# A change to a kernel

A Trainium2 kernel in raw Bass. Each change is traced through the code before it is run; then its result is given, and at the end why.

## The inputs

From the reference program:

~~~python
kernel_name = 'mk_perceiver_d1_seqx_r8_88a35f'
~~~

The reference program's inputs, by name, type and shape:

~~~text
x: float32 [16, 64, 256]
ctx_2048: float32 [16, 128, 256]
itok_BxS_0_1023: int32 [16, 64]
L0_xattn_W_kvc: float32 [256, 64]
L0_xattn_W_dq: float32 [256, 96]
L0_xattn_W_uq: float32 [96, 2048]
L0_xattn_W_qr: float32 [96, 1024]
L0_xattn_W_uk: float32 [64, 2048]
L0_xattn_W_kr: float32 [64, 64]
L0_xattn_W_uv: float32 [64, 2048]
L0_xattn_W_o: float32 [2048, 256]
L0_attn_W_qkv: float32 [768, 256]
L0_attn_b_qkv: float32 [768]
L0_attn_W_out: float32 [256, 256]
L0_attn_b_out: float32 [256]
L0_ffn_router_w: float32 [256, 64]
L0_ffn_router_bias: float32 [64]
L0_ffn_wg: float32 [64, 256, 64]
L0_ffn_wu: float32 [64, 256, 64]
L0_ffn_wd: float32 [64, 64, 256]
L0_ffn_swg: float32 [2, 256, 256]
L0_ffn_swu: float32 [2, 256, 256]
L0_ffn_swd: float32 [2, 256, 256]
~~~

## The kernel

This version passes the check below. Parts that the changes do not touch are left out, as marked.

~~~python
from contextlib import ExitStack
import concourse.bass as bass
from concourse import mybir
ALU = mybir.AluOpType
ACT = mybir.ActivationFunctionType
F32 = mybir.dt.float32
BF16 = mybir.dt.bfloat16
I32 = mybir.dt.int32
U32 = mybir.dt.uint32
AX = mybir.AxisListType
P = 128
NB, LQ, D = 16, 64, 256
LK = 128
N = NB * LQ
NT = N // P
BT = P // LQ
DC = D // P
H, HD = 16, 128
# ... lines 19 to 22 left out
HPAIR = H // 2
SD = D // H
ASCALE = float(SD ** -0.5)
NEG = -1e30
EPS = 1e-5
E, F, TOPK = 64, 64, 4
NSH, HS = 2, 256
CAP = P
SLOTS = N * TOPK
NBLK = (SLOTS + E * (CAP - 1)) // CAP
QB = 4
QBUF = 4
NQ = -(-NBLK // (QB * QBUF)) * QBUF
# ... lines 36 to 50 stand in the diff
    with stack:
        def sb(name, shape, dt=F32):
            return stack.enter_context(nc.sbuf_tensor(name, shape, dt))
        def sem(name):
            return stack.enter_context(nc.semaphore(name))
        x_sb = sb("x_sb", [P, NT, D])
        ctx_sb = sb("ctx_sb", [P, BT, D])
# ... lines 58 to 66 left out
        bv_sb = sb("bv_sb", [P, D])
        bout_sb = sb("bout_sb", [P, D])
        rw_sb = sb("rw_sb", [P, DC, E])
        rb_sb = sb("rb_sb", [P, E])
# ... lines 71 to 76 left out
        big = sb("big", [P, 8192 + H * HD])
        flat_g = big[:, 0:8192]
# ... lines 79 to 87 left out
        uvo_sb = sb("uvo_sb", [P, H // 4, 2, D])
        w_qkvT = sb("w_qkvT", [P, DC, 3 * D])
        w_outT = sb("w_outT", [P, 2, D])
        neg_mask = sb("neg_mask", [P, NT, LK], BF16)
        key_iota = sb("key_iota", [P, LK])
# ... lines 93 to 102 stand in the diff
        qcT = sb("qcT", [QC, P])
        KK = sb("KK", [P, BT, LK])
        kr_a = sb("kr_a", [P, BT * LK])
        kr_b = sb("kr_b", [P, BT * LK])
# ... lines 107 to 110 left out
        xp = sb("xp", [P, BT, HPAIR, LK])
# ... lines 112 to 114 left out
        an = sb("an", [P, D])
# ... lines 116 to 119 left out
        qbd = sb("qbd", [P, BT, DC, P // SD, LQ])
        a_max = sb("a_max", [P, BT, HPAIR])
        a_rec = sb("a_rec", [P, BT, HPAIR])
        ap = sb("ap", [P, HPAIR, BT, LQ])
        apT = sb("apT", [P, HPAIR, P])
        aON = sb("aON", [P, BT, HPAIR, SD])
# ... lines 126 to 139 stand in the diff
        hidT = sb("hidT", [P, 2, 512])
        GW = 512 * DC
        shared = big[:, 0:3 * GW]
# ... lines 143 to 145 left out
        slot_f = sb("slot_f", [P, TOPK, NT])
        slot_u = sb("slot_u", [P, TOPK, NT], U32)
        gate_j = sb("gate_j", [P, TOPK, NT])
        cnt_i = sb("cnt_i", [P, 2, E], I32)
        cnt_f = sb("cnt_f", [P, 3, E])
# ... lines 151 to 153 left out
        w_blk = big[:, 3 * GW:3 * GW + QBUF * QB * WROW].rearrange("p (k j n) -> p k j n", k=QBUF, j=QB)
# ... lines 155 to 158 left out
        chosen_b = sb("chosen_b", [P, NT, E], BF16)
        ZW = 2048
        zeros = big[:, 3 * GW:3 * GW + ZW]
        x_blk = [QT_flat[:, 1024:2048], xpT_flat[:, 0:1024], xpT_flat[:, 1024:2048],
                 ON[:, :, :, :].rearrange("p a b c -> p (a b c)")]
# ... lines 164 to 180 stand in the diff
        got = [sem(f"got{k}") for k in range(GB)]
        ld_x, ld_ctx, ld_w1, ld_w2, ld_small, ld_late, st_out = (sem(n) for n in (
            "ld_x", "ld_ctx", "ld_w1", "ld_w2", "ld_small", "ld_late", "st_out"))
        zeroed, consts, masks, mask_step = (sem(n) for n in ("zeroed", "consts", "masks", "mask_step"))
        su_pe, su_ev = sem("su_pe"), sem("su_ev")
        names = """x_stat x_aggr x_veps x_rstd x_norm x_nT_pe x_nT x_ctxT_pe x_ctxT x_kvT_pe x_kvT
            x_qcT_pe x_qcT x_kr_pe x_krb x_kr x_kvn_pe x_kvn x_q_pe x_q x_qr_pe x_sin0 x_sin1 x_qn0 x_qn1 x_qt_pe0 x_qt_pe1 x_qt_pe2 x_qt_pe3 x_qt0 x_qt1 x_qt2 x_qt3
            x_s0_pe x_s1_pe x_mx0 x_mx1 x_sub0 x_sub1 x_exp0 x_exp1
            x_pl0_pe x_ph0_pe x_pl1_pe x_ph1_pe x_pl0 x_ph0 x_pl1 x_ph1
            x_o0_pe x_o1_pe x_rec0 x_rec1 x_on0 x_on1 x_ot0_pe x_ot1_pe x_ot0 x_ot1 x_y_pe x_res
# ... lines 191 to 197 stand in the diff
        def done(eng, name, t):
            if isinstance(t, int) and t < 0:
                return
            eng.wait_ge(S[name], t + 1)
        ZEROS = NBLK * CAP * D // P // ZW
        def g_not_first(g):
            return not isinstance(g, int) or g >= QBUF
# ... lines 205 to 212 left out
        def form_uvo(g):
            bk = bank(5 + g % 3)
            return ([(bk[(j // 2) * KVC:(j // 2 + 1) * KVC, (j % 2) * D:(j % 2 + 1) * D],
                      st_kuvT[:, 1, 4 * g + j, :], w_o_sb[:, 4 * g + j, :]) for j in range(4)],
# ... lines 217 to 235 stand in the diff
            for g in range(QBUF):
                step(g, g, 0)
            with eng.Fori(1, NQ // QBUF - 1) as i:
                for k in range(QBUF):
                    step(QBUF * i + k, k, i)
            for g in range(NQ - QBUF, NQ):
                step(g, g % QBUF, g // QBUF)
        def shared_hidden(eng, ops, u):
# ... lines 244 to 247 left out
            ops.tensor_tensor(hid[:, k, :], silu[:, k, :], bank(2 + k), ALU.mult).then_inc(S["f_hid"], 1)
        def shared_result(eng, ops, u):
            done(eng, "f_y_pe", u)
            done(eng, "f_acc", u - 1)
            ops.tensor_tensor(x_sb[:, u, :], x_sb[:, u, :], bank(6)[:, 0:D],
                              ALU.add).then_inc(S["f_acc"], 1)
        @block.sync
        def _(sp):
            sp.dma_start(ctx_sb[:, :, :], ctxr[0]).then_inc(ld_ctx, 16)
            sp.dma_start(st_uqT, w_uqT).then_inc(ld_w1, 16)
            sp.dma_start(st_kuvT[:, 0, :, :], w_ukuvT[:, 0, :, :]).then_inc(ld_w1, 16)
            sp.dma_start(w_qr_sb[:, :], w_qr).then_inc(ld_w1, 16)
            sp.dma_start(st_kuvT[:, 1, :, :], w_ukuvT[:, 1, :, :]).then_inc(ld_late, 16)
            sp.dma_start(w_o_sb, w_o.rearrange("(h p) d -> p h d", p=HD)).then_inc(ld_late, 16)
            sp.dma_start(w_qkvT[:, :, :], w_qkv_T).then_inc(ld_late, 16)
            sp.dma_start(w_outT[:, :, :], w_out_T).then_inc(ld_late, 16)
            sp.dma_start(bqk_sb[:, :], b_qk).then_inc(ld_late, 16)
            sp.dma_start(bv_sb[:, :], b_v.rearrange("(o d) -> o d", o=1).to_broadcast([P, D])).then_inc(ld_late, 16)
            sp.dma_start(bout_sb[:, :], b_out.rearrange("(o d) -> o d", o=1).to_broadcast([P, D])).then_inc(ld_late, 16)
            sp.dma_start(x_sb[:, 1:, :], xr[:, 1:, :]).then_inc(ld_late, 16)
            sp.dma_start(rb_sb[:, :], router_b.rearrange("(o e) -> o e", o=1).to_broadcast([P, E])).then_inc(ld_r, 16)
            sp.dma_start(rw_sb[:, :, :], router_w.rearrange("(p c) e -> p c e", c=DC)).then_inc(ld_r, 16)
            with sp.Fori(1, NT) as t:
                done(sp, "x_ctxT_pe", t - 1)
                sp.dma_start(ctx_sb[:, :, :], ctxr[t]).then_inc(ld_ctx, 16)
            sp.wait_ge(su_ev, SETUP)
            gate, up, down = halves(shared)
            for dst, src in ((gate, swg), (up, swu)):
                sp.dma_start(dst.rearrange("p (s n) -> p s n", s=NSH),
                             src.rearrange("s (p c) h -> p s (c h)", c=DC)).then_inc(ld_shared, 16)
            sp.dma_start(down, swd.rearrange("s (n p) d -> p (s n) d", p=P)).then_inc(ld_shared, 16)
            sp.wait_ge(su_ev, SETUP + 1)
            xs_flat = xs.rearrange("(p r) d -> p (r d)", p=P)
            for n in range(ZEROS):
                sp.dma_start(xs_flat[:, n * ZW:(n + 1) * ZW], zeros).then_inc(zero_done, 16)
            picks = [sp.alloc_register(f"expert{j}") for j in range(QB)]
            def load_tokens(g, k):
                if g_not_first(g):
                    done(sp, "q_xT_pe", g - QBUF)
                sp.dma_start(x_blk[k].rearrange("p (j d) -> p j d", j=QB),
                             xs.rearrange("(g j p) d -> g p j d", j=QB, p=P)[g]).then_inc(ld_tok[k], 16)
# ... lines 289 to 294 stand in the diff
                    sp.dma_start(w_blk[:, k, j, :], w_exp[bass.ds(e, 1), :, :].rearrange("o p n -> p (o n)")).then_inc(ld_exp[k], 16)
                if not (isinstance(g, int) and g == NQ - 1):
                    if isinstance(g, int) and g == 0:
                        sp.wait_ge(scattered, 16 * TOPK * NT)
                        load_tokens(0, 0)
                    load_tokens(g + 1, (k + 1) % QBUF)
            sp.wait_ge(zero_done, 16 * ZEROS)
            sp.wait_ge(eid_ready, 1)
            run_quads(sp, load_quad)
            for t in range(NT):
                done(sp, "combined", TOPK * t + TOPK - 1)
                sp.dma_start(outr[:, t, :], x_sb[:, t, :]).then_inc(st_out, 16)
            sp.wait_ge(st_out, 16 * NT)
        @block.gpsimd
        def _(pool):
# ... lines 310 to 314 left out
            g.memset(half_neg[:, :], -0.5).then_inc(zeroed, 1)
# ... lines 316 to 319 left out
            g.iota(e_iota[:, :], pattern=[[1, E]], base=0, channel_multiplier=0,
# ... lines 321 to 343 left out
            def x_rstd(t):
                done(pool, "x_veps", t)
                g.tensor_tensor(rstd[:, 0, 1:2], rstd[:, 0, 0:1], half_neg[:, :], ALU.pow).then_inc(S["x_rstd"], 1)
            def x_qn(t):
                done(pool, "x_sin0", t)
                hh = H // 2
                g.tensor_tensor(QN[:, 0:hh, KVC:], QN[:, 0:hh, KVC:], rt_b[:, 0:hh, :], ALU.add).then_inc(S["x_qn0"], 1)
            def a_rstd(t):
                done(pool, "a_veps", t)
                g.tensor_tensor(rstd[:, 1, 1:2], rstd[:, 1, 0:1], half_neg[:, :], ALU.pow).then_inc(S["a_rstd"], 1)
            def a_qbd(t):
                done(pool, "a_q", t)
                done(pool, "a_s_pe", t - 1)
                for b in range(BT):
                    for c in range(DC):
                        last = g.tensor_tensor(
                            qbd[:, b, c, :, :],
                            qT[:, c, b * LQ:(b + 1) * LQ].unsqueeze(1).to_broadcast([P, P // SD, LQ]),
                            head_of[:, :].unsqueeze(2).to_broadcast([P, P // SD, LQ]), ALU.mult)
                        last.then_inc(S["a_qbd"], 1)
            def a_resb(t):
                done(pool, "x_res", t)
                done(pool, "a_stat", t)
                done(pool, "a_norm", t)
# ... lines 368 to 378 stand in the diff
                for j in range(TOPK):
                    g.indirect_dma_start(
                        out=xs, out_offset=bass.IndirectOffsetOnAxis(ap=slot_u[:, j, t:t + 1], axis=0),
                        in_=x3[:, t, :], in_offset=None).then_inc(scattered, 16)
            def store_quad(gq, k, _):
# ... lines 384 to 389 left out
            for n in range(TOPK * NT):
                t, j = divmod(n, TOPK)
# ... lines 392 to 396 left out
        def _(dve):
            v = nc.vector
            def turned_key_weights():
                dve.wait_ge(ld_w2, 48)
                v.tensor_scalar(w_kr_rot[:, 0:HALF], w_kr_sb[:, HALF:R], -1.0, None, ALU.mult).then_inc(masks, 1)
                v.tensor_copy(w_kr_rot[:, HALF:R], w_kr_sb[:, 0:HALF]).then_inc(masks, 1)
            def band_masks():
# ... lines 404 to 407 left out
                dist = xp[:, 0, :, :].rearrange("p h k -> p (h k)").rearrange("p (t k) -> p t k", t=NT)
                dist2 = rt_b[:, :, :].rearrange("p h r -> p (h r)").rearrange("p (t k) -> p t k", t=NT)
                v.tensor_tensor(dist, key_iota[:, :].unsqueeze(1).to_broadcast([P, NT, LK]),
                                seg_f[:, :].unsqueeze(2).to_broadcast([P, NT, LK]), ALU.subtract).then_inc(masks, 1)
                dve.wait_ge(masks, 4)
                v.tensor_scalar(dist2, dist, 0.0, NEG, ALU.is_gt, ALU.mult).then_inc(masks, 1)
                v.tensor_scalar(dist, dist, float(-LOOKBACK), NEG, ALU.is_lt, ALU.mult).then_inc(masks, 1)
                dve.wait_ge(masks, 6)
                v.tensor_tensor(neg_mask[:, :, :], dist, dist2, ALU.add).then_inc(masks, 1)
                dve.wait_ge(masks, 7)
            def keep(n, formed):
                _, dst, src = formed
                dve.wait_ge(su_pe, n + 1)
                v.tensor_copy(dst, src).then_inc(su_ev, 1)
            def s_uvo(g):
                keep(4 + g, form_uvo(g))
                if g == 3:
                    v.memset(zeros, 0.0).then_inc(su_ev, 1)
            def norm_stats(t, k, pre, before):
                if before:
                    done(dve, before, t)
                elif isinstance(t, int):
                    dve.wait_ge(*((ld_x, 16) if t == 0 else (ld_late, 16 * LATE)))
                v.memset(held[:, :], 0.0)
                v.bn_stats(stats[:, k, :], x_sb[:, t, :]).then_inc(S[pre + "_stat"], 1)
                done(dve, pre + "_stat", t)
                v.memset(held[:, :], 0.0)
                v.bn_aggr(mv[:, k, :], stats[:, k, :]).then_inc(S[pre + "_aggr"], 1)
                done(dve, pre + "_aggr", t)
                v.tensor_scalar(rstd[:, k, 0:1], mv[:, k, 1:2], EPS, None, ALU.add).then_inc(S[pre + "_veps"], 1)
            def norm_apply(t, k, pre, dst, reader):
                done(dve, pre + "_rstd", t)
                done(dve, reader, t - 1)
                v.tensor_scalar(dst[:, :], x_sb[:, t, :], mv[:, k, 0:1], rstd[:, k, 1:2],
                                ALU.subtract, ALU.mult).then_inc(S[pre + "_norm"], 1)
# ... lines 443 to 455 left out
            def x_kr(t):
# ... lines 457 to 460 left out
                v.tensor_tensor(kr_b[KVC:P, :], bank(0)[KVC:P, BT * LK:2 * BT * LK], rope_k_sb[KVC:P, 1, :], ALU.mult).then_inc(S["x_krb"], 1)
                done(dve, "x_krb", t)
                done(dve, "x_s1_pe", t - 1)
                v.tensor_tensor(KK[KVC:P, :, :], kr_a[KVC:P, :].rearrange("p (b k) -> p b k", b=BT),
                                kr_b[KVC:P, :].rearrange("p (b k) -> p b k", b=BT), ALU.add).then_inc(S["x_kr"], 1)
# ... lines 466 to 469 left out
            def x_rope(t):
# ... lines 471 to 473 left out
                for n, b in enumerate((4, 0)):
                    src = bank(b).rearrange("p (h r) -> p h r", h=hh)
# ... lines 476 to 484 left out
                v.tensor_tensor(QN[:, hh:, KVC:], QN[:, hh:, KVC:], rt_b[:, hh:, :], ALU.add).then_inc(S["x_qn1"], 1)
            def x_soft(t, b):
                s = ps[:, 2 * b:2 * b + 2, :].rearrange("p a (h k) -> p (a h) k", k=LK)
                done(dve, f"x_s{b}_pe", t)
                v.tensor_reduce(x_max[:, b, :], s, AX.X, ALU.max).then_inc(S[f"x_mx{b}"], 1)
                done(dve, f"x_mx{b}", t)
                done(dve, f"x_ph{b}_pe", t - 1)
                v.tensor_tensor(xp[:, b, :, :], s, x_max[:, b, :].unsqueeze(2).to_broadcast([P, HPAIR, LK]),
                                ALU.subtract).then_inc(S[f"x_sub{b}"], 1)
# ... lines 494 to 497 left out
            def x_on(t, b):
                banks = ((1, 4), (3, 0))[b]
                done(dve, f"x_o{b}_pe", t)
                for n, k in enumerate(banks):
                    o = bank(k)[:, 0:4 * (KVC + 1)].rearrange("p (h c) -> p h c", h=4)
                    v.reciprocal(x_rec[:, b, 4 * n:4 * n + 4], o[:, :, KVC]).then_inc(S[f"x_rec{b}"], 1)
                dve.wait_ge(S[f"x_rec{b}"], 2 * t + 2)
                done(dve, f"x_ot{b}_pe", t - 1)
                for n, k in enumerate(banks):
                    o = bank(k)[:, 0:4 * (KVC + 1)].rearrange("p (h c) -> p h c", h=4)
                    last = v.tensor_tensor(ON[:, b, 4 * n:4 * n + 4, :], o[:, :, 0:KVC],
                                           x_rec[:, b, 4 * n:4 * n + 4].unsqueeze(2).to_broadcast([P, 4, KVC]), ALU.mult)
                last.then_inc(S[f"x_on{b}"], 1)
            def x_res(t):
                done(dve, "x_y_pe", t)
                done(dve, "x_norm", t)
                v.tensor_tensor(x_sb[:, t, :], x_sb[:, t, :], bank(4)[:, 0:D], ALU.add).then_inc(S["x_res"], 1)
# ... lines 515 to 522 left out
            def a_v(t):
                done(dve, "a_v_pe", t)
                done(dve, "a_o_pe", t - 1)
                v.tensor_tensor(v_nat[:, :, 0:2 * SD], bank(7)[:, 0:D].rearrange("p (h d) -> p h d", h=HPAIR),
                                bv_sb[:, :].rearrange("p (h d) -> p h d", h=HPAIR), ALU.add).then_inc(S["a_v"], 1)
            def a_soft(t):
                s = ps[:, 5:7, :].rearrange("p b (h k) -> p b h k", k=LQ)
                done(dve, "a_s_pe", t)
                v.tensor_reduce(a_max[:, :, :], s, AX.X, ALU.max).then_inc(S["a_mx"], 1)
                done(dve, "a_mx", t)
                done(dve, "a_ph_pe", t - 1)
                for b in range(BT):
                    last = v.tensor_tensor(ap[:, :, b, :], s[:, b, :, :],
                                           a_max[:, b, :].unsqueeze(2).to_broadcast([P, HPAIR, LQ]), ALU.subtract)
                last.then_inc(S["a_sub"], 1)
            def a_on(t):
# ... lines 539 to 544 left out
                for par in range(2):
                    rows = slice(LQ * par, LQ * par + LQ)
                    last = v.tensor_tensor(
                        aON[rows, :, :, :], o[rows, :, :, SD * par:SD * par + SD],
                        a_rec[rows, :, :].unsqueeze(3).to_broadcast([LQ, BT, HPAIR, SD]), ALU.mult)
                last.then_inc(S["a_on"], 1)
            def a_res(t):
# ... lines 552 to 557 stand in the diff
                ("x", 6): x_kr, ("a", 3): a_v, ("x", 8): x_rope, ("a", 4.5): a_soft,
# ... lines 559 to 572 stand in the diff
                ins.then_inc(route, 1)
# ... lines 574 to 596 stand in the diff
            link(v.tensor_copy(cnt_i[:, 0, :], bank(5)[:, 0:E]))
            link(v.tensor_scalar(cnt_i[:, 1, :], cnt_i[:, 0, :], CAP - 1, None, ALU.add))
            link(v.tensor_scalar(cnt_i[:, 0, :], cnt_i[:, 1, :], CAP.bit_length() - 1, None, ALU.logical_shift_right))
            link(v.tensor_copy(cnt_f[:, 2, :], cnt_i[:, 0, :]))
            link(v.tensor_copy(cnt_f[:, 0, :], cnt_i[:, 0, :]))
            src, step = 0, 1
            while step < E:
                dst = 1 - src
                v.tensor_copy(cnt_f[:, dst, 0:step], cnt_f[:, src, 0:step]).then_inc(route, 1)
                steps[0] += 1
                link(v.tensor_tensor(cnt_f[:, dst, step:], cnt_f[:, src, step:], cnt_f[:, src, 0:E - step], ALU.add))
                src, step = dst, 2 * step
            ends = cnt_f[:, src, :]
            firsts = cnt_f[:, 1 - src, :]
            link(v.tensor_tensor(firsts, ends, cnt_f[:, 2, :], ALU.subtract))
            link(v.tensor_scalar(cnt_f[:, 2, :], ends, part_iota[:, 0:1], None, ALU.is_le))
            link(v.tensor_reduce(eid_col[:, :], cnt_f[:, 2, :], AX.X, ALU.add))
            link(v.tensor_scalar(eid_col[:, :], eid_col[:, :], float(E - 1), None, ALU.min))
            link(v.tensor_scalar(firsts, firsts, float(CAP), None, ALU.mult))
            assert steps[0] == EID_STEPS, steps
# ... lines 617 to 640 stand in the diff
                up = bank(2).rearrange("p (j w f) -> p j w f", j=QB, w=2)[:, :, 1, :]
                v.tensor_tensor(hid_q, sil_q.unsqueeze(2).to_broadcast([P, QB, 2, F]),
                                up.unsqueeze(2).to_broadcast([P, QB, 2, F]), ALU.mult).then_inc(S["q_hid"], 1)
                if not (isinstance(g, int) and g < 1):
# ... lines 645 to 656 left out
            for n in range(TOPK * NT):
                t, j = divmod(n, TOPK)
                dve.wait_ge(got[n % GB], 16 * (n // GB + 1))
                done(dve, "combined", n - 1)
                v.scalar_tensor_tensor(x_sb[:, t, :], y_got[:, n % GB, :], gate_j[:, j, t:t + 1], x_sb[:, t, :],
                                       ALU.mult, ALU.add).then_inc(S["combined"], 1)
        @block.scalar
        def _(act):
            s = nc.scalar
            for dst, src, s_ld in (
                    (x_sb[:, 0, :], xr[:, 0, :], ld_x),
# ... lines 668 to 671 left out
                act.dma_start(dst, src).then_inc(s_ld, 16)
            def x_ctxT(t):
                done(act, "x_ctxT_pe", t)
                done(act, "x_kvT_pe", t - 1)
                s.copy(ctxT[:, :, :, :], bank(0).rearrange("p (c b k) -> p c b k", c=DC, b=BT)).then_inc(S["x_ctxT"], 1)
            def x_kvT(t):
                done(act, "x_kvT_pe", t)
                done(act, "x_s1_pe", t - 1)
                s.copy(KK[0:KVC, :, :], bank(2)[0:KVC, 0:BT * LK].rearrange("p (b k) -> p b k", b=BT)).then_inc(S["x_kvT"], 1)
            def x_kvn(t):
# ... lines 682 to 685 left out
                s.copy(kv_nat[:, :, 0:KVC], bank(1)[:, 0:BT * KVC].rearrange("p (b c) -> p b c", b=BT)).then_inc(S["x_kvn"], 1)
            def x_q(t):
                done(act, "x_q_pe", t)
                done(act, "x_qt_pe3", t - 1)
                s.copy(QN[:, :, 0:KVC], ps[:, 2:4, :].rearrange("p a (h c) -> p (a h) c", c=KVC)).then_inc(S["x_q"], 1)
# ... lines 691 to 697 left out
            def x_exp(t, b):
                done(act, f"x_sub{b}", t)
                s.activation(xp[:, b, :, :], xp[:, b, :, :], ACT.Exp, scale=XSCALE).then_inc(S[f"x_exp{b}"], 1)
            def x_pl(t, b):
                done(act, f"x_pl{b}_pe", t)
                done(act, f"x_o{b}_pe", t - 1)
                s.copy(xpT[:, b, 0:4, :], bank((4, 0)[b]).rearrange("p (h n) -> p h n", h=4)).then_inc(S[f"x_pl{b}"], 1)
            def x_ot(t, b):
                done(act, f"x_ot{b}_pe", t)
                done(act, "x_y_pe", t - 1)
                s.copy(OT[:, :, :, b, :], bank((1, 2)[b]).rearrange("p (k r q) -> p k r q", k=H // 4, r=2)).then_inc(S[f"x_ot{b}"], 1)
            def a_qk(t):
                done(act, "a_qk_pe", t)
                if not isinstance(t, int) or t > 0:
# ... lines 712 to 720 left out
            def a_exp(t):
                done(act, "a_sub", t)
                s.activation(ap[:, :, :, :], ap[:, :, :, :], ACT.Exp, scale=ASCALE).then_inc(S["a_exp"], 1)
            def a_pl(t):
                done(act, "a_pl_pe", t)
                done(act, "a_o_pe", t - 1)
                s.copy(apT[:, 0:4, :], bank(7).rearrange("p (h n) -> p h n", h=4)).then_inc(S["a_pl"], 1)
                done(act, "a_ph_pe", t)
                s.copy(apT[:, 4:8, :], bank(5).rearrange("p (h n) -> p h n", h=4)).then_inc(S["a_ph"], 1)
            def a_ot(t):
# ... lines 731 to 747 stand in the diff
                s.copy(hidT[:, u % 2, :], bank(4)).then_inc(S["f_hT"], 1)
            for u in range(NT):
                done(act, "f_gu_pe", u)
                done(act, "f_hid", u - 2)
# ... lines 752 to 757 stand in the diff
                done(act, "q_up_pe", g - 1)
                s.copy(xT_q.rearrange("p (a n) -> p a n", a=2), ps[:, 0:2, :]).then_inc(S["q_xT"], 1)
            def quad(g, k, i):
# ... lines 761 to 764 left out
                if not (isinstance(g, int) and g == NQ - 1):
# ... lines 766 to 769 left out
        def _(pe):
            m = nc.tensor
            pe.wait_ge(consts, 11)
            def tr(dst, src):
                return m.transpose(dst, src, ident[0:src.shape[0], 0:src.shape[0]])
# ... lines 775 to 778 left out
            def s_uvo(g):
                if g == 0:
                    pe.wait_ge(ld_late, 16 * LATE)
                    pe.wait_ge(su_ev, 4)
                if g == 3:
                    pe.wait_ge(su_ev, 5)
# ... lines 785 to 825 left out
            def x_q(t):
                done(pe, "x_qcT", t)
                if isinstance(t, int) and t == 0:
# ... lines 829 to 831 left out
                    pe.wait_ge(su_ev, 4)
# ... lines 833 to 868 left out
            def x_p(t, b):
                done(pe, f"x_exp{b}", t)
                if b == 1:
                    done(pe, "x_ph0", t)
                lo, hi = ((4, 0), (0, 2))[b]
                for name, k, p0 in ((f"x_pl{b}_pe", lo, 0), (f"x_ph{b}_pe", hi, 4)):
                    for h in range(4):
                        last = tr(bank(k)[:, h * P:(h + 1) * P], xp[:, b, p0 + h, :])
                    last.then_inc(S[name], 1)
            def x_o(t, b):
                done(pe, f"x_pl{b}", t)
                done(pe, f"x_ph{b}", t)
                w = KVC + 1
                for n, k in enumerate(((1, 4), (3, 0))[b]):
                    for h in range(4):
                        last = m.matmul(bank(k)[:, h * w:(h + 1) * w], xpT[:, b, 4 * n + h, :], kv_nat[:, b, :],
                                        start=True, stop=True)
                last.then_inc(S[f"x_o{b}_pe"], 1)
            def x_ot(t, b):
                done(pe, f"x_on{b}", t)
                for k in range(H // 4):
                    last = tr(bank((1, 2)[b])[:, k * P:(k + 1) * P], ON[:, b, 2 * k:2 * k + 2, :])
                last.then_inc(S[f"x_ot{b}_pe"], 1)
            def x_y(t):
                done(pe, "x_ot0", t)
                done(pe, "x_ot1", t)
                if isinstance(t, int) and t == 0:
                    pe.wait_ge(su_ev, SETUP)
# ... lines 897 to 907 left out
            def a_qk(t):
                done(pe, "a_nT", t)
                done(pe, "a_res", t - 1)
# ... lines 911 to 915 left out
            def a_v(t):
                done(pe, "a_on", t - 1)
                for c in range(DC):
                    last = m.matmul(bank(7)[:, 0:D], anT[:, c, :], w_qkvT[:, c, 2 * D:3 * D],
                                    start=(c == 0), stop=(c == DC - 1))
                last.then_inc(S["a_v_pe"], 1)
            def a_s(t):
                pe.wait_ge(S["a_qbd"], 4 * t + 4)
                done(pe, "a_k", t)
                for b in range(BT):
                    for p in range(HPAIR):
                        c, h = divmod(2 * p, P // SD)
                        m.matmul(bank(5 + b)[:, p * LQ:(p + 1) * LQ], qbd[:, b, c, h:h + 2, :],
                                 kT[:, c, b * LQ:(b + 1) * LQ], start=(p == 0), stop=False,
                                 skip_group_check=True)
                    last = m.matmul(bank(5 + b), pick[:, b, :, :],
                                    causal[:, b, :].unsqueeze(1).to_broadcast([P, HPAIR, LQ]),
                                    start=False, stop=True, skip_group_check=True)
                last.then_inc(S["a_s_pe"], 1)
# ... lines 935 to 940 stand in the diff
                    last.then_inc(S[name], 1)
            def a_o(t):
                done(pe, "a_pl", t)
# ... lines 944 to 951 left out
            def a_ot(t):
                done(pe, "a_on", t)
                for b in range(BT):
                    last = tr(bank(5)[:, b * P:(b + 1) * P], aON[:, b, :, :])
                last.then_inc(S["a_ot_pe"], 1)
            def a_y(t):
                done(pe, "a_ot", t)
                for par in range(2):
# ... lines 960 to 988 stand in the diff
                done(pe, "f_silu", u - 2)
                done(pe, "f_hid", u - 2)
                gate, up, _ = halves(shared)
                for w, b in ((gate, k), (up, 2 + k)):
                    w = w.rearrange("p (s c n) -> p c s n", s=NSH, c=DC)
                    for c in range(DC):
                        last = m.matmul(bank(b), xT[:, c, u, :], w[:, c, :, :], start=(c == 0), stop=(c == DC - 1))
                last.then_inc(S["f_gu_pe"], 1)
            def down_products(u):
# ... lines 998 to 1001 left out
                for n in range(4):
                    last = m.matmul(bank(6)[:, 0:D], hidT[:, k, n * P:(n + 1) * P], down[:, n, :],
                                    start=(n == 0), stop=(n == 3))
                last.then_inc(S["f_y_pe"], 1)
            def turn_hidden(u):
                done(pe, "f_hid", u)
                done(pe, "f_hT", u - 1)
                for n in range(4):
# ... lines 1010 to 1016 stand in the diff
                    m.matmul(bank(7)[:, (t + 1) * E:], ones_b[:, :],
                             chosen_b[:, t, :].unsqueeze(1).to_broadcast([P, later, E]),
                             start=False, stop=(t == NT - 2), skip_group_check=True)
                for t in range(NT):
                    last = m.matmul(bank(5)[:, 0:E], ones_b[:, :], chosen_b[:, t, :],
                                    start=(t == 0), stop=(t == NT - 1))
                last.then_inc(rank_pe, 1)
            for u in range(NT):
# ... lines 1025 to 1027 left out
                if u == EID_AT:
                    pe.wait_ge(route, EID_STEPS)
                    m.matmul(bank(5)[0:1, 0:P], eid_col[:, :], ident[:, :], start=True, stop=True).then_inc(eid_pe, 1)
# ... lines 1031 to 1037 left out
            def turn_tokens(g, k, i):
                pe.wait_ge(ld_tok[k], 16 * (i + 1))
                done(pe, "q_xT", g - 1)
                for j in range(QB):
                    tokens = x_blk[k][:, j * D:(j + 1) * D].rearrange("p (n c) -> p c n", c=DC)
# ... lines 1043 to 1080 left out
            pe.wait_ge(eid_ready, 1)
# ... lines 1082 to 1094 left out
def expert_rows(wg, wu, wd):
    import numpy as np
    ins = np.concatenate([wg.reshape(E, P, DC, F), wu.reshape(E, P, DC, F)], axis=3).reshape(E, P, 2 * DC * F)
# ... lines 1098 to 1135 left out
~~~

## The check

Each version is built for the chip and then run in the instruction-level simulator with its race detector on. The run must end, and the outputs must be finite and agree with the reference within bounds. A version can fail by a data race, a semaphore race, a deadlock, NaN or inf, wrong values, a read of memory that it has not written, or a refusal by the build. The simulator fills memory that was never written with NaN and refuses most reads of bytes that still belong to an earlier tile.

## Change 1, to the kernel above

~~~diff
--- before.py
+++ after.py
@@ -36,15 +36,18 @@
 NBLK = NQ * QB
 WROW = 2 * DC * F + D // 2
 GB = 4
-CHOSEN_STEPS = 4 + 2 * NT + 1 + TOPK + 4
-EID_STEPS = CHOSEN_STEPS + 5 + 2 * (E.bit_length() - 1) + 5
+EID_STEPS = 5 + 2 * (E.bit_length() - 1) + 5
+SUB_STEPS = EID_STEPS + 1 + 2 * TOPK + 2
+GATE_STEPS = SUB_STEPS + 4 + 2 * TOPK
 RANKS_AT, EID_AT = 1, 3
 LATE = 8
 LEAD = 2
-ORDER = [("x", 1), ("y", 18), ("x", 2), ("a", 0), ("x", 3), ("x", 4), ("a", 0.5), ("x", 5), ("x", 6),
-         ("x", 7), ("a", 1), ("x", 8), ("a", 2), ("s", 0), ("a", 3), ("x", 9), ("s", 1), ("x", 10),
-         ("s", 2), ("x", 11), ("a", 4), ("x", 12), ("s", 3), ("a", 4.5), ("x", 12.5), ("x", 14),
-         ("x", 13), ("a", 4.7), ("a", 5), ("x", 16), ("x", 15), ("a", 6), ("x", 17), ("a", 7), ("a", 8)]
+ORDER = [("x", 1), ("b", 1), ("y", 18), ("b", 2), ("x", 2), ("a", 0), ("x", 3), ("x", 4), ("a", 0.5),
+         ("b", 3), ("x", 5), ("x", 6), ("x", 7), ("a", 1), ("x", 8), ("a", 2), ("s", 0), ("a", 3),
+         ("x", 9), ("s", 1), ("x", 10), ("b", 4), ("s", 2), ("x", 11), ("a", 4), ("x", 12), ("b", 5),
+         ("s", 3), ("a", 4.5), ("x", 12.5), ("x", 14), ("b", 6), ("x", 13), ("a", 4.7), ("a", 5),
+         ("x", 16), ("x", 15), ("a", 6), ("x", 17), ("b", 7)]
+PICKS = 11
 def build(nc, x, ctx, seg, w_kvc, w_dq, w_uqT, w_qr, w_ukuvT, w_kr, w_o, w_qkv_T, b_qk, b_v,
           w_out_T, b_out, router_w, router_b, w_exp, swg, swu, swd, rope_k, rope_q, out, xs, ys):
     stack = ExitStack()
@@ -93,10 +96,12 @@
         seg_f = sb("seg_f", [P, NT])
         e_iota = sb("e_iota", [P, E])
         half_neg = sb("half_neg", [P, 1])
-        stats = sb("stats", [P, 2, 6])
+        stats = sb("stats", [P, 3, 6])
         held = sb("held", [P, 1])
-        mv = sb("mv", [P, 2, 2])
-        rstd = sb("rstd", [P, 2, 2])
+        mv = sb("mv", [P, 3, 2])
+        rstd = sb("rstd", [P, 3, 2])
+        rn = sb("rn", [P, D])
+        rnT = sb("rnT", [P, DC, P])
         xn = sb("xn", [P, D])
         xnT = sb("xnT", [P, DC, P])
         ctxT = sb("ctxT", [P, DC, BT, LK])
@@ -126,14 +131,14 @@
         aOT = sb("aOT", [P, 2, BT, LQ])
         xT = sb("xT", [P, DC, NT, P])
         logit = sb("logit", [P, NT, E])
-        biased = sb("biased", [P, NT, E])
+        biased = sb("biased", [P, E])
         comb = sb("comb", [P, NT, E])
         chosen = sb("chosen", [P, NT, E])
         picked = sb("picked", [P, NT, E])
         slot_of = sb("slot_of", [P, NT, E])
-        top_v = sb("top_v", [P, NT, 8])
-        top_i = sb("top_i", [P, NT, 8], U32)
-        top_f = sb("top_f", [P, NT, 8])
+        top_v = sb("top_v", [P, 8])
+        top_i = sb("top_i", [P, 8], U32)
+        top_f = sb("top_f", [P, 8])
         row_s = sb("row_s", [P, 3, NT])
         silu = sb("silu", [P, 2, 512])
         hid = sb("hid", [P, 2, 512])
@@ -164,17 +169,16 @@
         y_blk = [QN_flat[:, 0:1024], QN_flat[:, 1024:2048], QT_flat[:, 0:1024],
                  OT[:, :, :, :, :].rearrange("p a b c d -> p (a b c d)")]
         xT_q = rt_b[:, :, :].rearrange("p h r -> p (h r)")
-        x3 = xp[:, :, :, :].rearrange("p a b c -> p (a b c)").rearrange("p (t d) -> p t d", t=NT)
-        is_all = qbd[:, :, :, :, :].rearrange("p a b c d -> p (a b c d)").rearrange(
-            "p (j t e) -> p j t e", j=TOPK, t=NT)
+        x3 = big[:, 5120:5120 + NT * D].rearrange("p (t d) -> p t d", t=NT)
+        is_all = big[:, 7168:7168 + NT * TOPK * E].rearrange("p (t j e) -> p t j e", j=TOPK, t=NT)
         y_got = uvo_sb[:, :, :, :].rearrange("p a b c -> p (a b c)")[:, 0:GB * D].rearrange("p (k d) -> p k d", k=GB)
         ps = stack.enter_context(nc.psum_tensor("ps", [P, 8, 512], F32))
         def bank(b):
             return ps[:, b, :]
         ld_r = sem("ld_r")
         ld_shared, zero_done, scattered = (sem(n) for n in ("ld_shared", "zero_done", "scattered"))
-        route, route_ex, rank_pe, eid_pe, slots_ready, eid_ready = (sem(n) for n in (
-            "route", "route_ex", "rank_pe", "eid_pe", "slots_ready", "eid_ready"))
+        route, route_ex, rank_pe, eid_pe, slots_ready, eid_ready, chosen_ready = (sem(n) for n in (
+            "route", "route_ex", "rank_pe", "eid_pe", "slots_ready", "eid_ready", "chosen_ready"))
         ld_tok = [sem(f"ld_tok{k}") for k in range(QBUF)]
         ld_exp = [sem(f"ld_exp{k}") for k in range(QBUF)]
         st_y = [sem(f"st_y{k}") for k in range(QBUF)]
@@ -191,7 +195,7 @@
             a_stat a_aggr a_veps a_rstd a_norm a_nT_pe a_nT a_qk_pe a_q a_k a_qbd a_v_pe a_v
             a_s_pe a_mx a_sub a_exp a_pl_pe a_ph_pe a_pl a_ph a_o_pe a_rec a_on a_ot_pe a_ot
             a_y_pe a_res a_resb
-            r_stat r_aggr r_veps r_rstd r_norm r_T_pe r_T r_l_pe""".split()
+            r_pick r_rstd r_keep r_T_pe r_T r_l_pe""".split()
         names += ["f_gu_pe", "f_silu", "f_hid", "f_hT_pe", "f_hT", "f_y_pe", "f_acc", "q_xT_pe", "q_xT",
                   "q_up_pe", "q_silu", "q_hid", "q_hT_pe", "q_hT", "q_down_pe", "q_y", "combined"]
         S = {n: sem(n) for n in names}
@@ -217,19 +221,21 @@
                     uvo_sb[:, g, :, :], bk.rearrange("p (r d) -> p r d", r=2))
         SETUP = 8
         block = stack.enter_context(nc.Block())
-        def interleave(steps, t_x, t_a):
+        def interleave(steps, t_x, t_a, t_b):
+            tiles = {"x": t_x, "y": t_a, "a": t_a, "b": t_b}
             for kind, what in ORDER:
-                if kind == "s" and t_a is None and kind in steps:
-                    steps[kind](what)
-                t = t_x if kind == "x" else None if kind == "s" else t_a
-                if t is not None and (kind, what) in steps:
-                    steps[(kind, what)](t)
+                if kind == "s":
+                    if t_a is None and kind in steps and t_x == 0:
+                        steps[kind](what)
+                elif tiles[kind] is not None and (kind, what) in steps:
+                    steps[(kind, what)](tiles[kind])
         def run_tiles(eng, steps):
-            interleave(steps, 0, None)
-            interleave(steps, 1, 0)
+            interleave(steps, 0, None, None)
+            interleave(steps, 1, 0, None)
             with eng.Fori(2, NT) as t:
-                interleave(steps, t, t - 1)
-            interleave(steps, None, NT - 1)
+                interleave(steps, t, t - 1, t - 2)
+            interleave(steps, None, NT - 1, NT - 2)
+            interleave(steps, None, None, NT - 1)
         def halves(buf):
             return buf[:, 0:GW], buf[:, GW:2 * GW], buf[:, 2 * GW:3 * GW].rearrange("p (n d) -> p n d", d=D)
         def run_quads(eng, step):
@@ -289,6 +295,8 @@
             def load_quad(g, k, _):
                 if g_not_first(g):
                     done(sp, "q_down_pe", g - QBUF)
+                elif g == 2:
+                    sp.wait_ge(route, GATE_STEPS)
                 sp.load(picks, eid_i[0:1, bass.ds(QB * g, QB)])
                 for j in range(QB):
                     e = sp.snap(picks[j], min_val=0, max_val=E - 1)
@@ -368,11 +376,16 @@
                 if isinstance(t, int) and t == 0:
                     pool.wait_ge(ld_late, 16 * LATE)
                 g.tensor_tensor(x_sb[:, t, :], x_sb[:, t, :], bout_sb[:, :], ALU.add).then_inc(S["a_resb"], 1)
-            run_tiles(pool, {("x", 1): x_rstd, ("x", 8): x_qn,
+            def r_rstd(t):
+                pool.wait_ge(S["r_pick"], PICKS * t + 3)
+                g.tensor_tensor(rstd[:, 2, 1:2], rstd[:, 2, 0:1], half_neg[:, :], ALU.pow).then_inc(S["r_rstd"], 1)
+            def r_keep(t):
+                pool.wait_ge(S["r_pick"], PICKS * t + 4)
+                if isinstance(t, int) and t == 0:
+                    pool.wait_ge(su_ev, SETUP)
+                g.tensor_copy(x3[:, t, :], rn[:, :]).then_inc(S["r_keep"], 1)
+            run_tiles(pool, {("b", 2): r_rstd, ("b", 5): r_keep, ("x", 1): x_rstd, ("x", 8): x_qn,
                              ("a", 0): a_rstd, ("a", 2): a_qbd, ("a", 3): a_resb})
-            for t in range(NT):
-                done(pool, "r_veps", t)
-                g.tensor_tensor(rstd[:, 0, 1:2], rstd[:, 0, 0:1], half_neg[:, :], ALU.pow).then_inc(S["r_rstd"], 1)
             pool.wait_ge(zero_done, 16 * ZEROS)
             pool.wait_ge(slots_ready, 1)
             for t in range(NT):
@@ -552,6 +565,41 @@
                 done(dve, "a_y_pe", t)
                 done(dve, "a_resb", t)
                 v.tensor_tensor(x_sb[:, t, :], x_sb[:, t, :], bank(6)[:, 0:D], ALU.add).then_inc(S["a_res"], 1)
+            def r_norm(t):
+                def step(n, ins):
+                    ins.then_inc(S["r_pick"], 1)
+                    dve.wait_ge(S["r_pick"], PICKS * t + n)
+                done(dve, "a_res", t)
+                v.memset(held[:, :], 0.0)
+                step(1, v.bn_stats(stats[:, 2, :], x_sb[:, t, :]))
+                v.memset(held[:, :], 0.0)
+                step(2, v.bn_aggr(mv[:, 2, :], stats[:, 2, :]))
+                step(3, v.tensor_scalar(rstd[:, 2, 0:1], mv[:, 2, 1:2], EPS, None, ALU.add))
+                done(dve, "r_rstd", t)
+                done(dve, "r_T_pe", t - 1)
+                done(dve, "r_keep", t - 1)
+                v.tensor_scalar(rn[:, :], x_sb[:, t, :], mv[:, 2, 0:1], rstd[:, 2, 1:2],
+                                ALU.subtract, ALU.mult).then_inc(S["r_pick"], 1)
+            def r_choose(t):
+                def step(n, ins):
+                    ins.then_inc(S["r_pick"], 1)
+                    dve.wait_ge(S["r_pick"], PICKS * t + n)
+                done(dve, "r_l_pe", t)
+                if isinstance(t, int) and t == 0:
+                    dve.wait_ge(ld_r, 32)
+                    dve.wait_ge(su_ev, SETUP)
+                logits_t = bank(7)[:, D:D + E]
+                v.tensor_copy(logit[:, t, :], logits_t).then_inc(S["r_pick"], 1)
+                step(6, v.tensor_tensor(biased[:, :], logits_t, rb_sb[:, :], ALU.add))
+                v.memset(held[:, :], 0.0)
+                step(7, v.max(top_v[:, :], biased[:, :]))
+                v.memset(held[:, :], 0.0)
+                step(8, v.max_index(top_i[:, :], top_v[:, :], biased[:, :]))
+                step(9, v.tensor_copy(top_f[:, :], top_i[:, :]))
+                step(10, v.tensor_tensor(is_all[:, t, :, :], e_iota[:, :].unsqueeze(1).to_broadcast([P, TOPK, E]),
+                                         top_f[:, 0:TOPK].unsqueeze(2).to_broadcast([P, TOPK, E]), ALU.is_equal))
+                v.tensor_reduce(chosen[:, t, :], is_all[:, t, :, :].rearrange("p j e -> p e j"), AX.X,
+                                ALU.add).then_inc(S["r_pick"], 1)
             run_tiles(dve, {
                 "s": s_uvo,
                 ("x", 1): x_norm, ("x", 2): x_nT, ("a", 0): a_stats, ("x", 4): x_qcT, ("a", 0.5): a_norm, ("a", 1): a_nT,
@@ -559,14 +607,7 @@
                 ("x", 10): lambda t: x_soft(t, 0), ("x", 11): lambda t: x_soft(t, 1),
                 ("x", 12): lambda t: x_ph(t, 0), ("x", 14): lambda t: x_ph(t, 1),
                 ("x", 13): lambda t: x_on(t, 0), ("a", 6): a_on,
-                ("x", 15): lambda t: x_on(t, 1), ("a", 8): a_res, ("y", 18): x_res})
-            for t in range(NT):
-                norm_stats(t, 0, "r", "a_res")
-                done(dve, "r_rstd", t)
-                v.tensor_scalar(x3[:, t, :], x_sb[:, t, :], mv[:, 0, 0:1], rstd[:, 0, 1:2],
-                                ALU.subtract, ALU.mult).then_inc(S["r_norm"], 1)
-            dve.wait_ge(S["r_l_pe"], NT)
-            dve.wait_ge(ld_r, 32)
+                ("x", 15): lambda t: x_on(t, 1), ("b", 2): a_res, ("y", 18): x_res, ("b", 3): r_norm, ("b", 6): r_choose})
             steps = [0]
             def link(ins):
                 steps[0] += 1
@@ -574,23 +615,8 @@
                 dve.wait_ge(route, steps[0])
             def over_e(a):
                 return a.unsqueeze(2).to_broadcast([P, NT, E])
-            link(v.tensor_copy(logit[:, :, :], bank(1).rearrange("p (t e) -> p t e", t=NT)))
-            link(v.tensor_tensor(biased[:, :, :], logit[:, :, :],
-                                 rb_sb[:, :].unsqueeze(1).to_broadcast([P, NT, E]), ALU.add))
-            link(v.tensor_reduce(row_s[:, 0, :], logit[:, :, :], AX.X, ALU.max))
-            link(v.tensor_tensor(logit[:, :, :], logit[:, :, :], over_e(row_s[:, 0, :]), ALU.subtract))
-            for t in range(NT):
-                link(v.max(top_v[:, t, :], biased[:, t, :]))
-                link(v.max_index(top_i[:, t, :], top_v[:, t, :], biased[:, t, :]))
-            link(v.tensor_copy(top_f[:, :, :], top_i[:, :, :]))
-            for j in range(TOPK):
-                link(v.tensor_tensor(is_all[:, j, :, :], e_iota[:, :].unsqueeze(1).to_broadcast([P, NT, E]),
-                                     over_e(top_f[:, :, j]), ALU.is_equal))
-            link(v.tensor_tensor(chosen[:, :, :], is_all[:, 0, :, :], is_all[:, 1, :, :], ALU.add))
-            link(v.tensor_tensor(picked[:, :, :], is_all[:, 2, :, :], is_all[:, 3, :, :], ALU.add))
-            link(v.tensor_tensor(chosen[:, :, :], chosen[:, :, :], picked[:, :, :], ALU.add))
-            link(v.tensor_copy(chosen_b[:, :, :], chosen[:, :, :]))
-            assert steps[0] == CHOSEN_STEPS, steps
+            dve.wait_ge(S["r_pick"], PICKS * NT)
+            v.tensor_copy(chosen_b[:, :, :], chosen[:, :, :]).then_inc(chosen_ready, 1)
             for u in range(LEAD):
                 shared_hidden(dve, v, u)
             dve.wait_ge(rank_pe, 1)
@@ -617,24 +643,31 @@
             link(v.tensor_tensor(slot_of[:, :, :], bank(7).rearrange("p (t e) -> p t e", t=NT),
                                  firsts.unsqueeze(1).to_broadcast([P, NT, E]), ALU.add))
             for j in range(TOPK):
-                link(v.tensor_tensor(picked[:, :, :], is_all[:, j, :, :], slot_of[:, :, :], ALU.mult))
+                link(v.tensor_tensor(picked[:, :, :], is_all[:, :, j, :], slot_of[:, :, :], ALU.mult))
                 link(v.tensor_reduce(slot_f[:, j, :], picked[:, :, :], AX.X, ALU.add))
             v.tensor_copy(slot_u[:, :, :], slot_f[:, :, :]).then_inc(slots_ready, 1)
             dve.wait_ge(eid_pe, 1)
             v.tensor_copy(eid_i[:, :], bank(5)[0:1, 0:P]).then_inc(eid_ready, 1)
-            for u in range(LEAD, NT):
+            def shared_tile(u):
                 shared_hidden(dve, v, u)
                 shared_result(dve, v, u - 2)
-            shared_result(dve, v, NT - 2)
-            shared_result(dve, v, NT - 1)
+            shared_tile(LEAD)
+            link(v.tensor_reduce(row_s[:, 0, :], logit[:, :, :], AX.X, ALU.max))
+            link(v.tensor_tensor(logit[:, :, :], logit[:, :, :], over_e(row_s[:, 0, :]), ALU.subtract))
+            assert steps[0] == SUB_STEPS, steps
+            shared_tile(LEAD + 1)
             dve.wait_ge(route_ex, 1)
             link(v.tensor_tensor(comb[:, :, :], chosen[:, :, :], logit[:, :, :], ALU.mult))
             link(v.tensor_reduce(row_s[:, 1, :], comb[:, :, :], AX.X, ALU.add))
             link(v.reciprocal(row_s[:, 2, :], row_s[:, 1, :]))
             link(v.tensor_tensor(comb[:, :, :], comb[:, :, :], over_e(row_s[:, 2, :]), ALU.mult))
             for j in range(TOPK):
-                link(v.tensor_tensor(picked[:, :, :], is_all[:, j, :, :], comb[:, :, :], ALU.mult))
+                shared_tile(LEAD + 2 + j)
+                link(v.tensor_tensor(picked[:, :, :], is_all[:, :, j, :], comb[:, :, :], ALU.mult))
                 link(v.tensor_reduce(gate_j[:, j, :], picked[:, :, :], AX.X, ALU.add))
+            assert steps[0] == GATE_STEPS and LEAD + 2 + TOPK == NT, steps
+            shared_result(dve, v, NT - 2)
+            shared_result(dve, v, NT - 1)
             def quad(g, k, i):
                 done(dve, "q_silu", g)
                 done(dve, "q_hT_pe", g - 1)
@@ -731,17 +764,18 @@
                 done(act, "a_ot_pe", t)
                 done(act, "a_y_pe", t - 1)
                 s.copy(aOT[:, :, :, :], bank(5)[:, 0:2 * P].rearrange("p (b r q) -> p r b q", b=BT, r=2)).then_inc(S["a_ot"], 1)
+            def r_T(t):
+                done(act, "r_T_pe", t)
+                done(act, "r_l_pe", t - 1)
+                src = bank(7)[:, 0:D].rearrange("p (c n) -> p c n", c=DC)
+                s.copy(rnT[:, :, :], src).then_inc(S["r_T"], 1)
+                s.copy(xT[:, :, t, :], src).then_inc(S["r_T"], 1)
             run_tiles(act, {
                 ("x", 1): x_ctxT, ("x", 3): x_kvT, ("a", 2): a_qk, ("x", 5): x_kvn, ("x", 7): x_q,
                 ("x", 9): x_qt, ("a", 4.7): a_exp, ("x", 10): lambda t: x_exp(t, 0),
                 ("x", 12.5): lambda t: x_exp(t, 1), ("a", 5): a_pl,
                 ("x", 12): lambda t: x_pl(t, 0), ("x", 14): lambda t: x_pl(t, 1),
-                ("a", 7): a_ot, ("x", 16): lambda t: x_ot(t, 0), ("x", 17): lambda t: x_ot(t, 1)})
-            for t in range(NT):
-                done(act, "r_T_pe", t)
-                s.copy(xT[:, :, t, :], bank(0)[:, 0:DC * P].rearrange("p (c n) -> p c n", c=DC)).then_inc(S["r_T"], 1)
-            act.wait_ge(route, 4)
-            s.activation(logit[:, :, :], logit[:, :, :], ACT.Exp).then_inc(route_ex, 1)
+                ("b", 1): a_ot, ("b", 4): r_T, ("x", 16): lambda t: x_ot(t, 0), ("x", 17): lambda t: x_ot(t, 1)})
             def turned(u):
                 done(act, "f_hT_pe", u)
                 done(act, "f_y_pe", u - 2)
@@ -752,6 +786,9 @@
                 s.activation(silu[:, u % 2, :], bank(u % 2), ACT.Silu).then_inc(S["f_silu"], 1)
                 if u > 0:
                     turned(u - 1)
+                if u == LEAD + 1:
+                    act.wait_ge(route, SUB_STEPS)
+                    s.activation(logit[:, :, :], logit[:, :, :], ACT.Exp).then_inc(route_ex, 1)
             turned(NT - 1)
             def xT_copy(g):
                 done(act, "q_xT_pe", g)
@@ -935,6 +972,8 @@
             def a_p(t):
                 done(pe, "a_exp", t)
                 done(pe, "a_v", t)
+                if not isinstance(t, int) or t > 0:
+                    pe.wait_ge(S["r_pick"], PICKS * (t - 1) + 6)
                 for name, k, p0 in (("a_pl_pe", 7, 0), ("a_ph_pe", 5, 4)):
                     for h in range(4):
                         last = tr(bank(k)[:, h * P:(h + 1) * P], ap[:, p0 + h, :, :])
@@ -960,29 +999,30 @@
                     last = m.matmul(bank(6)[:, 0:D], aOT[:, par, :, :], w_outT[:, par, :],
                                     start=(par == 0), stop=(par == 1))
                 last.then_inc(S["a_y_pe"], 1)
+            def r_T(t):
+                pe.wait_ge(S["r_pick"], PICKS * t + 4)
+                done(pe, "a_v", t + 1) if not (isinstance(t, int) and t == NT - 1) else None
+                if isinstance(t, int) and t == 0:
+                    pe.wait_ge(ld_r, 32)
+                odd_even = rn[:, :].rearrange("p (n c) -> p c n", c=DC)
+                for c in range(DC):
+                    last = tr(bank(7)[:, c * P:(c + 1) * P], odd_even[:, c, :])
+                last.then_inc(S["r_T_pe"], 1)
+            def r_l(t):
+                pe.wait_ge(S["r_T"], 2 * t + 2)
+                for c in range(DC):
+                    last = m.matmul(bank(7)[:, D:D + E], rnT[:, c, :], rw_sb[:, c, :],
+                                    start=(c == 0), stop=(c == DC - 1))
+                last.then_inc(S["r_l_pe"], 1)
             run_tiles(pe, {
                 "s": s_uvo,
                 ("x", 1): x_ctxT, ("x", 2): x_nT, ("a", 1): a_nT, ("x", 3): x_kvT, ("x", 4): x_qcT,
                 ("a", 2): a_qk, ("x", 5): x_kvn, ("x", 6): x_kr, ("x", 7): x_q, ("a", 3): a_v,
                 ("x", 8): x_qr, ("a", 4): a_s, ("x", 9): x_qt, ("x", 10): lambda t: x_s(t, 0),
                 ("a", 5): a_p, ("x", 11): lambda t: x_s(t, 1), ("a", 6): a_o,
-                ("x", 12): lambda t: x_p(t, 0), ("a", 7): a_ot, ("x", 13): lambda t: x_o(t, 0),
-                ("a", 8): a_y, ("x", 14): lambda t: x_p(t, 1), ("x", 15): lambda t: x_o(t, 1),
+                ("x", 12): lambda t: x_p(t, 0), ("b", 1): a_ot, ("x", 13): lambda t: x_o(t, 0),
+                ("b", 2): a_y, ("b", 4): r_T, ("b", 5): r_l, ("x", 14): lambda t: x_p(t, 1), ("x", 15): lambda t: x_o(t, 1),
                 ("x", 16): lambda t: x_ot(t, 0), ("x", 17): lambda t: x_ot(t, 1), ("y", 18): x_y})
-            pe.wait_ge(ld_r, 32)
-            for t in range(NT):
-                done(pe, "r_norm", t)
-                done(pe, "r_T", t - 1)
-                odd_even = x3[:, t, :].rearrange("p (n c) -> p c n", c=DC)
-                for c in range(DC):
-                    last = tr(bank(0)[:, c * P:(c + 1) * P], odd_even[:, c, :])
-                last.then_inc(S["r_T_pe"], 1)
-                done(pe, "r_T", t)
-                for c in range(DC):
-                    last = m.matmul(bank(1)[:, t * E:(t + 1) * E], xT[:, c, t, :], rw_sb[:, c, :],
-                                    start=(c == 0), stop=(c == DC - 1))
-                last.then_inc(S["r_l_pe"], 1)
-            pe.wait_ge(route, 1)
             pe.wait_ge(ld_shared, 48)
             def up_products(u):
                 k = u % 2
@@ -1010,7 +1050,7 @@
                     last = tr(bank(4)[:, n * P:(n + 1) * P], hid[:, u % 2, n * P:(n + 1) * P])
                 last.then_inc(S["f_hT_pe"], 1)
             def ranks():
-                pe.wait_ge(route, CHOSEN_STEPS)
+                pe.wait_ge(chosen_ready, 1)
                 m.matmul(bank(7), tri[:, :], chosen_b[:, :, :], start=True, stop=False, skip_group_check=True)
                 for t in range(NT - 1):
                     later = NT - 1 - t
~~~

### Trace

1. The diff, hunk by hunk.
- Constants: EID_STEPS, SUB_STEPS, GATE_STEPS and PICKS = 11. ORDER gains kind "b" entries 1 to 7, and loses ("a", 7) and ("a", 8).
- Buffers: stats, mv and rstd grow to three rows. rn and rnT are new. biased, top_v, top_i and top_f shrink to one tile.
- Views: x3 moves to big[5120:7168], is_all to big[7168:9216]. Semaphore chosen_ready is new.
- Names: r_pick and r_keep replace r_stat, r_aggr, r_veps and r_norm.
- interleave takes t_b. run_tiles has rounds (0,-,-), (1,0,-), a loop (t,t-1,t-2), then (-,7,6) and (-,-,7).
- SP: load_quad waits on route for GATE_STEPS at g == 2.
- Pool: r_rstd at ("b", 2), r_keep at ("b", 5). The old tail loop is gone.
- DVE: r_norm at ("b", 3), r_choose at ("b", 6), a_res at ("b", 2). The router chain after the tiles is shorter, and the gate work is mixed with the shared tiles.
- ACT: r_T at ("b", 4), a_ot at ("b", 1), and Exp at u == 3.
- PE: a_p gains a wait. r_T, r_l, a_ot and a_y become "b" steps. bank(7) replaces banks 0 and 1 for the router, and ranks waits on chosen_ready.

2. Setup steps "s". The condition is `t_a is None and kind in steps and t_x == 0`, true in round (0,-,-) only. The last round (-,-,7) has t_x None, so s_uvo runs once for each g. That double-run question is settled by `t_x == 0`.

3. Step counts. The E loop doubles step from 1 to 64, so it makes 6 trips of 2, or 12. The chain has 5 before, 12, and 5 after (firsts, is_le, reduce, min, mult): 22, and EID_STEPS = 5 + 2*6 + 5 = 22. SUB adds slot_of 1, 2*TOPK = 8, and 2: 33. GATE adds 4 + 8: 45. The asserts agree. LEAD + 2 + TOPK = 8 = NT.

4. r_pick counts. r_norm adds 1, 2, 3 and then the normalise as 4. r_choose adds the logit copy as 5, then 6 to 10, and the reduce as 11. PICKS = 11, so the arithmetic is consistent. Pool waits for +3 (variance plus eps) and +4 (rn); PE's a_p waits for +6 of the preceding tile.

5. Do the overlays in big collide? big holds 8192 + 2048 = 10240 floats. GW = 1024, so shared is 0:3072 and zeros 3072:5120. WROW = 2*2*64 + 128 = 384, so each w_blk slot is 4*384 = 1536 floats:
- k0 3072:4608
- k1 4608:6144
- k2 6144:7680
- k3 7680:9216.

k1 and k2 touch x3, but load_quad(0) waits `scattered, 16 * TOPK * NT` before g = 1 is begun. k2 and k3 touch is_all, and the g == 2 wait for GATE_STEPS stands before them on the same SP queue. Reads of is_all end with step 44. The early writers, r_keep and r_choose at t = 0, come behind DVE's x_res(0), which waits for PE's x_y(0), and x_y(0) waits `su_ev, SETUP`, so the setup weights have been consumed. No collision is seen here.

6. Now the queue order of each engine in one loop round, first trip t = 2, with tiles x = 2, a = 1, b = 0. ORDER begins x1, b1, y18, b2, x2, a0, x3, x4, a0.5, b3, x5, and so on.
- Pool, from its run_tiles dictionary: x_rstd(2), r_rstd(0) at b2, a_rstd(1) at a0, a_qbd(1) at a2, x_qn(2) at x8 (order of the last two by ORDER), a_resb(1), r_keep(0).
- DVE: x_norm(2) at x1, x_res(1) at y18, a_res(0) at b2, x_nT(2) at x2, a_stats(1) at a0, x_qcT(2) at x4, a_norm(1) at a0.5, r_norm(0) at b3.

Each engine has one instruction stream, and a wait at its head holds all that stands behind it.

7. Does r_rstd(0) at b2 get its input in time? Its line is `pool.wait_ge(S["r_pick"], PICKS * t + 3)`, so r_pick >= 3. The only increments of r_pick come from DVE, and the first three are in r_norm(0): bn_stats, bn_aggr, `step(3, v.tensor_scalar(rstd[:, 2, 0:1], ...))`. That is position b3 of the same round. No earlier round issues a "b" step, since t_b is None in rounds 0 and 1. So r_pick is 0 when Pool arrives.

8. Can DVE reach b3 while Pool stands there? Going down its list:
- x_norm(2) needs x_rstd(2), which Pool issues before r_rstd.
- a_res(0) needs a_y_pe from PE and a_resb(0), which Pool issued in round 1.
- a_stats(1) raises a_veps to 2.
- a_norm(1) is at a0.5. Its body is among the lines left out, but norm_apply, the printed helper, begins `done(dve, pre + "_rstd", t)`, and an's normalisation needs rstd[:, 1, 1:2], written only by Pool's a_rstd. With pre "a" and t = 1 the wait is a_rstd >= 2.

9. Who raises a_rstd to 2? Pool's a_rstd(1), position a0, behind r_rstd(0) at b2 on the same queue. a_rstd stands at 1 from round 1. The ring is closed:
- Pool r_rstd(0) waits for r_pick 3;
- r_pick 3 is in DVE r_norm(0), behind a_norm(1);
- a_norm(1) waits for a_rstd 2;
- a_rstd 2 is in Pool a_rstd(1), behind r_rstd(0).

Could the helper offset the tile? `tiles = {"x": t_x, "y": t_a, "a": t_a, "b": t_b}` gives both engines the same indices. The same ring would exist in every middle trip. In round (-,7,6) it holds too: r_rstd(6) precedes a_rstd(7), and a_norm(7) precedes r_norm(6).

10. Is the dictionary order of any help? Pool lists ("b", 2) first, but interleave walks ORDER, where ("b", 2) precedes ("a", 0). The position is what decides. No other engine increments r_pick or a_rstd.

11. Could something fail before round 2? Round 0 is the x work and setup, as before. Round 1 has a steps for tile 0, less a_ot, a_y and a_res, which move to round 2. PE's a_p wait is skipped for t = 0. In round 2, a_ot(0) writes bank(5) at b1 after `done(pe, "a_on", 0)`, so the a_o readers have finished, and ACT's a_ot copy then frees it through a_ot. bank(6) is written by a_y(0) at b2; PE's a_qk(1) comes later and its `done(pe, "a_res", t - 1)` precedes it. x_sb[:, 0, :] is updated by a_res(0) after a_resb(0). Nothing unordered shows in those printed lines.

12. The rest, briefly. On bank(7), r_T(t) waits a_v(t + 1), and ACT's two copies end before r_l through `2 * t + 2`. r_l's columns D:D+E are read by r_choose up to count 6, which a_p waits for before overwriting the bank. The operands are legal: Pool touches only SBUF (rn, x3, rstd), and DVE takes one PSUM input beside rb_sb. The Exp on logit waits SUB_STEPS, produced before shared_tile(3), whose silu ACT issues before its wait, so that order progresses. These places are never the first failure.

13. Weighing. The one finding is certain on every schedule, since it depends only on in-queue order: Pool and DVE stop in the first trip of the tile loop, with PE, ACT and SP left waiting behind them. The only unseen part is a_norm's body, and its need for a_rstd follows from the helper and the data. The forecast is a deadlock.

Verdict before the run: it deadlocks (chance of passing: 4 in 100).

### Result

The version deadlocked.

~~~text
DeadlockException: Deadlock detected!
simulate(): machine quiescent with 8 timeline(s) still parked — deadlock:
  Core 0: DVE waits for PL, PL waits for DVE.
  The program has branches, so an instruction said to be still to come may never run.
  Core 0: DVE is stuck at I-1200 (EventSemaphore, just before kernel.py:454): a_rstd (Sem204) is 1 and must be >= 2. PL I-624 (TensorTensor, kernel.py:361) would add 1, but comes 1 instruction after I-622, where PL is stuck; 1 more instruction would add to it.
  Core 0: PL is stuck at I-622 (TensorTensor, kernel.py:381): r_pick (Sem230) is 0 and must be >= 3. DVE I-1204 (BNStats, kernel.py:574) would add 1, but comes 3 instructions after I-1200, where DVE is stuck; 32 more instructions would add to it.
  Core 0: PE is stuck at I-2535 (EventSemaphore, just before kernel.py:811): a_norm (Sem205) is 1 and must be >= 2. DVE I-1201 (TensorScalarPtr, kernel.py:454) would add 1, but comes 1 instruction after I-1200, where DVE is stuck; 1 more instruction would add to it.
  Core 0: ACT is stuck at I-1906 (RegisterAlu, just before kernel.py:748): a_qk_pe (Sem208) is 1 and must be >= 2. PE I-2551 (Matmult, kernel.py:950) would add 1, but comes 14 instructions after I-2535, where PE is stuck; 1 more instruction would add to it.
  Core 0: SP is stuck at I-3476 (FusedRegOps, just before kernel.py:278): x_ctxT_pe (
~~~

## Trying a fix

Step 9's ring is what the message shows: DVE waits for a_rstd 2 (it is 1), PL for r_pick 3 (it is 0). Pool's r_rstd must follow a_rstd, so its key becomes ("b", 3). Separately, no wait orders r_keep(7) before the scatter DMAs that read x3.

~~~diff
--- before.py
+++ after.py
@@ -385,8 +385,9 @@
                     pool.wait_ge(su_ev, SETUP)
                 g.tensor_copy(x3[:, t, :], rn[:, :]).then_inc(S["r_keep"], 1)
-            run_tiles(pool, {("b", 2): r_rstd, ("b", 5): r_keep, ("x", 1): x_rstd, ("x", 8): x_qn,
+            run_tiles(pool, {("b", 3): r_rstd, ("b", 5): r_keep, ("x", 1): x_rstd, ("x", 8): x_qn,
                              ("a", 0): a_rstd, ("a", 2): a_qbd, ("a", 3): a_resb})
             pool.wait_ge(zero_done, 16 * ZEROS)
             pool.wait_ge(slots_ready, 1)
+            done(pool, "r_keep", NT - 1)
             for t in range(NT):
                 for j in range(TOPK):
~~~

At ("b", 3) Pool has issued a_rstd(t-1), so DVE passes a_norm and raises r_pick to 3, then Pool answers with r_rstd. The later Pool steps are needed only after r_norm. The r_keep wait asks for 8, exactly the copies made, and orders x3's last tile before its scatter. The remaining risk is a bank or overlay conflict in left-out lines that the deadlock hid. Chance of passing: 80 in 100.

The patched version passed the check.

The pass confirms that the new position of `r_rstd` breaks the ring; no chip ran the patched version. The move cures the fault and keeps all the new "b" steps inside the tile rounds; it gives up only an order that could not run. `done(pool, "r_keep", NT - 1)` adds one wait after the tiles. No run tested that line alone, so its need rests on the printed code. No other place to mend shows.

## Why change 1 failed

Rule, from the code and the message: two in-order streams must not each stand at a wait for an increment that the other issues only after its own wait is met. Before the change, Pool's `r_rstd` loop stood after `run_tiles`, behind every `a_rstd`, and DVE's router norms stood after its own tiles.

The scatter has a rule of its own: the issue of a DMA does not show that an earlier compute write on the same queue has landed. Before the change DVE wrote `x3` and later raised `slots_ready`, after waits that depended on those writes. With Pool's copy as the writer, DVE's `done(dve, "r_keep", t - 1)` covers tiles 0 to 6 and leaves tile 7. Without the added wait a race is likely (not run).

A chip would hang too: the Trainium skill's architecture page gives each engine its own instruction stream, synchronised only by semaphores.

The trace in hindsight. Steps 7 to 9 decided it, and they hold: the two counts and the two queue positions are as the message prints them.

Step 8 rested on the left-out body of `a_norm`, inferred from `norm_apply`; the message confirms that wait.

The trace checked `x3` against the weight slots but not the last `r_keep` copy against the scatter DMA, which the patched version also orders; the first run stopped before that place. That run did not test the bank(7) and Exp reasoning of step 12; the patched version passes with those lines unchanged.

To carry over. When a software pipeline gains a stage shared by several engines, write out each engine's issue order for one middle trip, and check that no wait stands ahead of an increment which the awaited engine needs first.
